# Semaphore waits, seeding and DMA issue order in the pipelined MLP/LoRA phase

A Trainium2 kernel in raw Bass, reviewed for correctness before it was run.

## The reference

~~~python
import numpy as np
import jax
import jax.numpy as jnp
def _softmax(x, axis=-1):
    return jax.nn.softmax(x, axis=axis)
def _gelu(x):
    return jax.nn.gelu(x, approximate=True)
def _silu(x):
    return jax.nn.silu(x)
def _sigmoid(x):
    return jax.nn.sigmoid(x)
def _layernorm(x, axis=-1, eps=1e-05):
    m = jnp.mean(x, axis=axis, keepdims=True)
    v = jnp.var(x, axis=axis, keepdims=True)
    return (x - m) / jnp.sqrt(v + eps)
def _scatter_add(tgt, idx, src, axis=0):
    return tgt.at[idx].add(src)
def _segment_sum(src, seg, n):
    return jax.ops.segment_sum(src, seg, n)
kernel_name = 'mk_sandwich_d1_jaxref_r8_29bc3e'
def setup_inputs(seed: int=0):
    np.random.seed(seed)
    _w = jnp.asarray
    def _L0_attn_setup():
        import jax, jax.numpy as jnp
        import numpy as np
        D_MODEL = 512
        D_XB = 128
        D_INNER = 512
        HEADDIM = 128
        DSTATE = 128
        NHEADS = D_INNER // HEADDIM
        DCONV = 4
        INTER = 1792
        EPS = 1e-05
        CHUNK = 128
        def rmsnorm(x, w):
            return x * jax.lax.rsqrt(jnp.mean(x * x, axis=-1, keepdims=True) + EPS) * w
        def silu(x):
            return x * jax.nn.sigmoid(x)
        def mamba2(x, w_in, conv_w, conv_b, A_log, D, dt_bias, w_out):
            B, L, _ = x.shape
            H, P, N = (NHEADS, HEADDIM, DSTATE)
            G = D_XB // P
            rep = H // G
            zxbcdt = x @ w_in.T
            z, xs, Bs, Cs, dt = jnp.split(zxbcdt, [D_INNER, D_INNER + D_XB, D_INNER + 2 * D_XB, 2 * D_INNER + 2 * D_XB], axis=-1)
            xBC = jnp.concatenate([xs, Bs, Cs], axis=-1)
            conv = jax.lax.conv_general_dilated(xBC.transpose(0, 2, 1), conv_w[:, None, :], (1,), [(DCONV - 1, 0)], feature_group_count=conv_w.shape[0])
            xBC = silu(conv.transpose(0, 2, 1) + conv_b)
            xs, Bs, Cs = jnp.split(xBC, [D_XB, 2 * D_XB], axis=-1)
            dt = jax.nn.softplus(dt + dt_bias)
            A = -jnp.exp(A_log)
            xh = jnp.repeat(xs.reshape(B, L, G, P), rep, axis=2)
            Bh = jnp.repeat(Bs.reshape(B, L, G, N), rep, axis=2)
            Ch = Cs.reshape(B, L, H, N)
            c, Q = (L // CHUNK, CHUNK)
            a = (dt * A).reshape(B, c, Q, H).transpose(0, 1, 3, 2)
            dtc = dt.reshape(B, c, Q, H).transpose(0, 1, 3, 2)
            Xc = xh.reshape(B, c, Q, H, P).transpose(0, 1, 3, 2, 4)
            Bc = Bh.reshape(B, c, Q, H, N).transpose(0, 1, 3, 2, 4)
            Cc = Ch.reshape(B, c, Q, H, N).transpose(0, 1, 3, 2, 4)
            cs = jnp.cumsum(a, axis=-1)
            tri = jnp.tril(jnp.ones((Q, Q), bool))
            Ldec = jnp.where(tri, jnp.exp(cs[..., :, None] - cs[..., None, :]), 0.0)
            Xdt = Xc * dtc[..., None]
            att = jnp.einsum('bchqn,bchkn->bchqk', Cc, Bc) * Ldec
            Yd = jnp.einsum('bchqk,bchkp->bchqp', att, Xdt)
            dec_end = jnp.exp(cs[..., -1:] - cs)
            states = jnp.einsum('bchq,bchqn,bchqp->bchpn', dec_end, Bc, Xdt)
            g = jnp.exp(cs[..., -1])
            def step(S, inp):
                gk, st = inp
                return (gk[:, :, None, None] * S + st, S)
            S0 = jnp.zeros((B, H, P, N), x.dtype)
            _, prev = jax.lax.scan(step, S0, (g.transpose(1, 0, 2), states.transpose(1, 0, 2, 3, 4)))
            prev = prev.transpose(1, 0, 2, 3, 4)
            Yo = jnp.einsum('bchqn,bchpn,bchq->bchqp', Cc, prev, jnp.exp(cs))
            Y = (Yd + Yo).transpose(0, 1, 3, 2, 4).reshape(B, L, H, P)
            Y = Y + D[:, None] * xh
            y = Y.reshape(B, L, D_INNER) * silu(z)
            return y @ w_out.T
        key = jax.random.key(seed)
        ks = jax.random.split(key, 10)
        B, L = (2, 256)
        proj_out = 2 * D_INNER + 2 * D_XB + NHEADS
        conv_dim = 2 * D_XB + D_INNER
        return {'hidden_states': jax.random.normal(ks[0], (B, L, D_MODEL), jnp.float32), 'w_in': jax.random.normal(ks[1], (proj_out, D_MODEL), jnp.float32) * 0.02, 'conv_w': jax.random.normal(ks[2], (conv_dim, DCONV), jnp.float32) * 0.1, 'conv_b': jnp.zeros((conv_dim,), jnp.float32), 'A_log': jnp.log(jnp.arange(1, NHEADS + 1, dtype=jnp.float32)), 'D': jnp.ones((NHEADS,), jnp.float32), 'dt_bias': jax.random.normal(ks[3], (NHEADS,), jnp.float32) * 0.1, 'w_out': jax.random.normal(ks[4], (D_MODEL, D_INNER), jnp.float32) * 0.02, 'ln1_w': jnp.ones((D_MODEL,), jnp.float32), 'ln2_w': jnp.ones((D_MODEL,), jnp.float32), 'gate_w': jax.random.normal(ks[5], (INTER, D_MODEL), jnp.float32) * 0.02, 'up_w': jax.random.normal(ks[6], (INTER, D_MODEL), jnp.float32) * 0.02, 'down_w': jax.random.normal(ks[7], (D_MODEL, INTER), jnp.float32) * 0.02}
    _L0_attn_in = _L0_attn_setup()
    def _L0_ffn_setup():
        import jax, jax.numpy as jnp
        import numpy as np
        B_, S, D_IN, D_OUT = (4, 256, 512, 512)
        N, RANK, ALPHA = (8, 16, 32)
        SCALE = ALPHA / RANK
        key = jax.random.key(seed)
        kx, ka, kb, kw, kbias = jax.random.split(key, 5)
        x = jax.random.normal(kx, (B_, S, D_IN), dtype=jnp.float32)
        lora_A = jax.random.normal(ka, (N, RANK, D_IN), dtype=jnp.float32) * (1.0 / np.sqrt(D_IN))
        lora_B = jax.random.normal(kb, (N, D_OUT, RANK), dtype=jnp.float32) * (1.0 / np.sqrt(RANK))
        W = jax.random.normal(kw, (D_OUT, D_IN), dtype=jnp.float32) * (1.0 / np.sqrt(D_IN))
        bias = jax.random.normal(kbias, (D_OUT,), dtype=jnp.float32) * 0.01
        lora_weights = jnp.full((N,), 1.0 / N, dtype=jnp.float32)
        return {'x': x, 'lora_A': lora_A, 'lora_B': lora_B, 'W': W, 'bias': bias, 'lora_weights': lora_weights}
    _L0_ffn_in = _L0_ffn_setup()
    _d = {'L0_attn_hidden_states': _L0_attn_in['hidden_states'], 'L0_attn_w_in': _L0_attn_in['w_in'], 'L0_attn_conv_w': _L0_attn_in['conv_w'], 'L0_attn_conv_b': _L0_attn_in['conv_b'], 'L0_attn_A_log': _L0_attn_in['A_log'], 'L0_attn_D': _L0_attn_in['D'], 'L0_attn_dt_bias': _L0_attn_in['dt_bias'], 'L0_attn_w_out': _L0_attn_in['w_out'], 'L0_attn_ln1_w': _L0_attn_in['ln1_w'], 'L0_attn_ln2_w': _L0_attn_in['ln2_w'], 'L0_attn_gate_w': _L0_attn_in['gate_w'], 'L0_attn_up_w': _L0_attn_in['up_w'], 'L0_attn_down_w': _L0_attn_in['down_w'], 'L0_ffn_lora_A': _L0_ffn_in['lora_A'], 'L0_ffn_lora_B': _L0_ffn_in['lora_B'], 'L0_ffn_W': _L0_ffn_in['W'], 'L0_ffn_bias': _L0_ffn_in['bias'], 'L0_ffn_lora_weights': _L0_ffn_in['lora_weights']}
    _x0 = _d['L0_attn_hidden_states']
    _d['L0_attn_hidden_states'] = jax.random.normal(jax.random.fold_in(jax.random.key(seed), 1), (2, 1024, 512), dtype=_x0.dtype)
    del _x0
    return _d
def reference(L0_attn_hidden_states, L0_attn_w_in, L0_attn_conv_w, L0_attn_conv_b, L0_attn_A_log, L0_attn_D, L0_attn_dt_bias, L0_attn_w_out, L0_attn_ln1_w, L0_attn_ln2_w, L0_attn_gate_w, L0_attn_up_w, L0_attn_down_w, L0_ffn_lora_A, L0_ffn_lora_B, L0_ffn_W, L0_ffn_bias, L0_ffn_lora_weights):
    def _L0_attn_ref(hidden_states, w_in, conv_w, conv_b, A_log, D, dt_bias, w_out, ln1_w, ln2_w, gate_w, up_w, down_w):
        import jax, jax.numpy as jnp
        import numpy as np
        D_MODEL = 512
        D_XB = 128
        D_INNER = 512
        HEADDIM = 128
        DSTATE = 128
        NHEADS = D_INNER // HEADDIM
        DCONV = 4
        INTER = 1792
        EPS = 1e-05
        CHUNK = 128
        def rmsnorm(x, w):
            return x * jax.lax.rsqrt(jnp.mean(x * x, axis=-1, keepdims=True) + EPS) * w
        def silu(x):
            return x * jax.nn.sigmoid(x)
        def mamba2(x, w_in, conv_w, conv_b, A_log, D, dt_bias, w_out):
            B, L, _ = x.shape
            H, P, N = (NHEADS, HEADDIM, DSTATE)
            G = D_XB // P
            rep = H // G
            zxbcdt = x @ w_in.T
            z, xs, Bs, Cs, dt = jnp.split(zxbcdt, [D_INNER, D_INNER + D_XB, D_INNER + 2 * D_XB, 2 * D_INNER + 2 * D_XB], axis=-1)
            xBC = jnp.concatenate([xs, Bs, Cs], axis=-1)
            conv = jax.lax.conv_general_dilated(xBC.transpose(0, 2, 1), conv_w[:, None, :], (1,), [(DCONV - 1, 0)], feature_group_count=conv_w.shape[0])
            xBC = silu(conv.transpose(0, 2, 1) + conv_b)
            xs, Bs, Cs = jnp.split(xBC, [D_XB, 2 * D_XB], axis=-1)
            dt = jax.nn.softplus(dt + dt_bias)
            A = -jnp.exp(A_log)
            xh = jnp.repeat(xs.reshape(B, L, G, P), rep, axis=2)
            Bh = jnp.repeat(Bs.reshape(B, L, G, N), rep, axis=2)
            Ch = Cs.reshape(B, L, H, N)
            c, Q = (L // CHUNK, CHUNK)
            a = (dt * A).reshape(B, c, Q, H).transpose(0, 1, 3, 2)
            dtc = dt.reshape(B, c, Q, H).transpose(0, 1, 3, 2)
            Xc = xh.reshape(B, c, Q, H, P).transpose(0, 1, 3, 2, 4)
            Bc = Bh.reshape(B, c, Q, H, N).transpose(0, 1, 3, 2, 4)
            Cc = Ch.reshape(B, c, Q, H, N).transpose(0, 1, 3, 2, 4)
            cs = jnp.cumsum(a, axis=-1)
            tri = jnp.tril(jnp.ones((Q, Q), bool))
            Ldec = jnp.where(tri, jnp.exp(cs[..., :, None] - cs[..., None, :]), 0.0)
            Xdt = Xc * dtc[..., None]
            att = jnp.einsum('bchqn,bchkn->bchqk', Cc, Bc) * Ldec
            Yd = jnp.einsum('bchqk,bchkp->bchqp', att, Xdt)
            dec_end = jnp.exp(cs[..., -1:] - cs)
            states = jnp.einsum('bchq,bchqn,bchqp->bchpn', dec_end, Bc, Xdt)
            g = jnp.exp(cs[..., -1])
            def step(S, inp):
                gk, st = inp
                return (gk[:, :, None, None] * S + st, S)
            S0 = jnp.zeros((B, H, P, N), x.dtype)
            _, prev = jax.lax.scan(step, S0, (g.transpose(1, 0, 2), states.transpose(1, 0, 2, 3, 4)))
            prev = prev.transpose(1, 0, 2, 3, 4)
            Yo = jnp.einsum('bchqn,bchpn,bchq->bchqp', Cc, prev, jnp.exp(cs))
            Y = (Yd + Yo).transpose(0, 1, 3, 2, 4).reshape(B, L, H, P)
            Y = Y + D[:, None] * xh
            y = Y.reshape(B, L, D_INNER) * silu(z)
            return y @ w_out.T
        res = hidden_states
        h = rmsnorm(hidden_states, ln1_w)
        h = res + mamba2(h, w_in, conv_w, conv_b, A_log, D, dt_bias, w_out)
        res = h
        h2 = rmsnorm(h, ln2_w)
        mlp = silu(h2 @ gate_w.T) * (h2 @ up_w.T) @ down_w.T
        return res + mlp
    def _L0_ffn_ref(x, lora_A, lora_B, W, bias, lora_weights):
        import jax, jax.numpy as jnp
        import numpy as np
        B_, S, D_IN, D_OUT = (4, 256, 512, 512)
        N, RANK, ALPHA = (8, 16, 32)
        SCALE = ALPHA / RANK
        h = jnp.einsum('bsd,nrd->nbsr', x, lora_A)
        coef = (SCALE * lora_weights)[:, None, None]
        lora_out = jnp.einsum('nbsr,nor->bso', h, lora_B * coef)
        base = jnp.einsum('bsd,od->bso', x, W) + bias
        return base + lora_out
    x = L0_attn_hidden_states
    x = x + _layernorm(_L0_attn_ref(_layernorm(x, axis=-1), L0_attn_w_in, L0_attn_conv_w, L0_attn_conv_b, L0_attn_A_log, L0_attn_D, L0_attn_dt_bias, L0_attn_w_out, L0_attn_ln1_w, L0_attn_ln2_w, L0_attn_gate_w, L0_attn_up_w, L0_attn_down_w), axis=-1)
    x = x + _layernorm(_L0_ffn_ref(_layernorm(x, axis=-1), L0_ffn_lora_A, L0_ffn_lora_B, L0_ffn_W, L0_ffn_bias, L0_ffn_lora_weights), axis=-1)
    return x
_drawn_inputs = setup_inputs
def setup_inputs(seed=0):
    import zlib
    import numpy as np
    out = dict(_drawn_inputs(seed))
    spreads = {'L0_attn_conv_b': (0.0, 0.8),
     'L0_attn_D': (1.0, 0.6),
     'L0_attn_ln1_w': (1.0, 0.6),
     'L0_attn_ln2_w': (1.0, 0.6),
     'L0_ffn_lora_weights': (0.125, 0.2)}
    factors = {'L0_attn_w_in': 8.0,
     'L0_attn_conv_w': 8.0,
     'L0_attn_A_log': 8.0,
     'L0_attn_dt_bias': 8.0,
     'L0_attn_w_out': 8.0,
     'L0_ffn_bias': 8.0,
     'L0_attn_gate_w': 64.0,
     'L0_attn_up_w': 64.0,
     'L0_attn_down_w': 64.0}
    for name, (base, spread) in spreads.items():
        noise = np.random.default_rng([zlib.crc32(name.encode()), seed]).standard_normal(out[name].shape)
        drawn = base * np.exp(spread * noise) if base else spread * noise
        out[name] = jnp.asarray(drawn.astype(out[name].dtype))
    for name, factor in factors.items():
        out[name] = (out[name] * factor).astype(out[name].dtype)
    return out
~~~

## The kernel before

This version failed with a data race:

~~~text
RaceCondition: Single-core race (core 0)
WRITE(m32) without proper synchronization with prior op READ(m32) which is DVE instruction #533, but this WRITE is only synchronized with DVE instructions through #532.
Prior Instruction I-6726 : DVE TensorTensor wait:S[m_hi_made]>=29 out=[dt.float32r@m_lo_set:[[1024, 128], [1, 512]]] in=[dt.float32@m32_set:[[512, 128], [1, 512]], dt.float32@m_hi_set:[[1024, 128], [1, 512]]] op=AluOpType.subtract  update:S[m_lo_made]++1
Current Instruction I-6738 : DVE TensorTensor wait:S[m_hi_made]>=29 out=[dt.float32@m32_set:[[512, 128], [1, 512]]] in=[dt.float32@p_u_set:[[512, 128], [1, 512]], dt.float32@g32_set:[[512, 128], [1, 512]]] op=AluOpType.mult  update:S[m_made]++1
~~~

Parts that the change does not touch are left out, as marked.

~~~python
from contextlib import ExitStack
import concourse.bass as bass
from concourse import mybir
F32 = mybir.dt.float32
F32R = mybir.dt.float32r
ALU = mybir.AluOpType
ACT = mybir.ActivationFunctionType
P = 128
EPS = 1e-5
BATCH, SEQ, D_MODEL = 2, 1024, 512
HEADS, STATE, TAPS = 4, 128, 4
D_INNER = 512
D_PROJ = 2 * D_INNER + 2 * P + HEADS
INTER = 1792
RANKS = 128
LORA_SCALE = 2.0
KD = D_MODEL // P
TILES = 4
BT = TILES * P
BLOCKS = BATCH * SEQ // BT
CPB = TILES // BATCH
CW = CPB * P
FT = INTER // P
ORDER = [b * CPB + c for c in range(CPB) for b in range(BATCH)]
CONV = 2 + HEADS
IN_GROUPS = [("dt", 2 * D_INNER + 2 * P, 0)] + \
# ... lines 27 to 29 left out
NG = len(IN_GROUPS)
IN_AT = [[0, 1], [2, 3], [4, 5], [6, 7], [8, 9], [10]]
EV_AT = [[0, 1], [2, 3], [4, 5], [6], [7, 8, 9], [10]]
CONV_AT = [[], [1], [2, 3], [4, 5], [6], []]
STEPS = TILES + 2
SEED = 2
class Signal:
    def __init__(self, nc, ctx, name, per, seeded=True):
        self.sem = ctx.enter_context(nc.semaphore(name))
# ... lines 39 to 42 left out
    def wait(self, engine, block, n=None):
        engine.wait_ge(self.sem, self.value(block, self.per if n is None else n))
    def seed(self, engine):
        engine.sem_inc(self.sem, self.base * self.per)
def waits_apart(engine, passed):
# ... lines 48 to 54 left out
def state_space_phase(nc, x, w_in, w_out, conv_w, conv_b, a_log, d_skip, dt_bias, ln1, h_scratch):
    with ExitStack() as ctx:
        def sb(name, shape, dt=F32):
            return ctx.enter_context(nc.sbuf_tensor(name, shape, dt))
        def psum(name):
            return ctx.enter_context(nc.psum_tensor(name, [P, 512], F32))
        def sig(name, per, seeded=True):
            return Signal(nc, ctx, name, per, seeded)
        NW = D_PROJ - HEADS
# ... lines 64 to 70 left out
        CX = CONV * BT
        cx = sb("cx", [P, 2 * CX])
        ZS = HEADS * BT
# ... lines 74 to 105 left out
        DH = TILES * HEADS
# ... lines 107 to 132 left out
        passed_pool, passed_vector = (ctx.enter_context(nc.semaphore(n)) for n in ("passed_pool", "passed_vector"))
# ... lines 134 to 148 left out
        @block.sync
        def _(sp):
            for t, src in ((ln1_sb, ln1), (cw_sb, conv_w), (cb_sb, conv_b), (head_sb, None)):
                if src is not None:
                    sp.dma_start(t[:], src).then_inc(par_in.sem, 16)
            for n, src in enumerate((a_log, d_skip, dt_bias)):
                sp.dma_start(head_sb[:, n, :], src).then_inc(par_in.sem, 16)
            def load(i, dst, signal):
                for b in range(BATCH):
                    src = x_blocks[b, bass.ds(i, 1)].rearrange("o p c d -> (o p) c d")
                    sp.dma_start(dst[:, b * CPB:(b + 1) * CPB, :], src).then_inc(signal.sem, 16)
            load(0, xin, x_in)
            for k in range(KD):
                sp.dma_start(cx[:, k * D_PROJ:(k + 1) * D_PROJ], w_in[k * P:(k + 1) * P, :]).then_inc(win_in.sem, 16)
            sp.dma_start(zs[:, 0:HEADS * D_MODEL].rearrange("p (h n) -> p h n", h=HEADS),
                         w_out.rearrange("(h p) n -> p h n", p=P)).then_inc(wout_in.sem, 16)
            load(0, xr, xr_in)
            def body(i, more):
                if more:
                    s["zt_ps"].wait(sp, i)
                    load(i + 1, xin, x_in)
                for q in range(TILES):
                    u = ORDER[q]
                    s["h_made"].wait(sp, i, q + 1)
                    sp.dma_start(h_scratch[bass.ds(i * TILES + u, 1)].rearrange("o p d -> (o p) d"),
                                 xr[:, u, :]).then_inc(h_out.sem, 16)
                h_out.wait(sp, i)
                if more:
                    load(i + 1, xr, xr_in)
# ... lines 178 to 181 left out
        def _(t):
            for v in pe.values():
                v.seed(t)
            def turn(j, first):
                if first is not None:
# ... lines 187 to 239 left out
            def back(i, q):
# ... lines 241 to 256 left out
                for h in range(HEADS):
                    for n, (l, r) in enumerate(split_passes(s_hi, s_lo, cp_hi, cp_lo)):
                        ins = nc.tensor.matmul(p_y[:, h * P:(h + 1) * P], l[:, h, :], r[:, h, :], start=False,
                                               stop=(h == HEADS - 1 and n == 2), skip_group_check=True)
                ins.then_inc(s["y_ps"].sem, 1)
            def output(i, q):
# ... lines 263 to 271 left out
            def body(i, more):
                for step in range(STEPS):
                    if step < TILES:
                        front(i, step, more)
                    if step == 0 and more:
                        turn(i + 1, 1)
                    if more:
# ... lines 279 to 292 left out
        def _(a):
            for v in act.values():
                v.seed(a)
            def turn(j):
                for u in range(TILES):
# ... lines 298 to 350 left out
            def body(i, more):
                for step in range(STEPS):
                    if step < TILES:
                        front(i, step)
                    if step == 0 and more:
                        turn(i + 1)
                    if more:
# ... lines 358 to 382 left out
        def _(g):
            for v in pool.values():
                v.seed(g)
            nc.gpsimd.memset(ident[:, :], 0.0).then_inc(mask_made.sem, 1)
            nc.gpsimd.memset(upper[:, :], 1.0).then_inc(mask_made.sem, 1)
# ... lines 388 to 466 left out
            def body(i, more):
                for step in range(STEPS):
                    if step < TILES:
                        front(i, step)
                    if step == 0 and more:
                        norm_scales(i + 1)
            consts.wait(g, 0, 5)
# ... lines 474 to 478 left out
        def _(v):
            for e in dve.values():
                e.seed(v)
            def norm(j):
                x_in.wait(v, j)
# ... lines 484 to 627 left out
            def body(i, more):
                for step in range(STEPS):
                    if step < TILES:
                        front(i, step)
                    if step == 0 and more:
                        norm(i + 1)
                        turn(i + 1)
# ... lines 635 to 658 left out
            nc.vector.tensor_tensor(wi_lo[:, :, :], wv[:, :, 0:NW], wi_hi[:, :, :].bitcast(F32), ALU.subtract)\
                .then_inc(w_lo_made.sem, 1)
            nc.vector.tensor_tensor(wdt[:, :, HEADS:], wv[:, :, NW:D_PROJ], wdt[:, :, 0:HEADS].bitcast(F32), ALU.subtract)\
                .then_inc(w_lo_made.sem, 1)
            nc.vector.tensor_tensor(flat(wo_lo[:, :, :]), zs[:, 0:HEADS * D_MODEL], flat(wo_hi[:, :, :].bitcast(F32)),
                                    ALU.subtract).then_inc(w_lo_made.sem, 1)
            turn(0)
            dt_start(0)
            neg_a_made.wait(v, 0, 1)
            dt_finish(0)
            dt_write(0)
            zeroed.wait(v, 0, 2)
            convolve(0, range(1, 1 + CONV))
            keep_history(0)
            with nc.vector.Fori(0, BLOCKS - 1) as i:
                body(i, True)
            body(BLOCKS - 1, False)
def mlp_phase(nc, x, ln2, gate, up, down, lora_a, lora_b, w_ffn, ffn_bias, lora_coef, h_scratch, out):
    with ExitStack() as ctx:
        def sb(name, shape, dt=F32):
            return ctx.enter_context(nc.sbuf_tensor(name, shape, dt))
        def psum(name):
            return ctx.enter_context(nc.psum_tensor(name, [P, 512], F32))
        def sig(name, per, seeded=True):
            return Signal(nc, ctx, name, per, seeded)
        D = D_MODEL
        PIECE = 2
        PIECES = FT // PIECE
        w_gu = sb("w_gu", [P, KD, 2, INTER])
        w_dn = sb("w_dn", [P, FT, D])
        gu_hi, gu_lo = sb("gu_hi", [P, 2, KD, 2, P], F32R), sb("gu_lo", [P, 2, KD, 2, P], F32R)
        dn_hi, dn_lo = sb("dn_hi", [P, 2, D], F32R), sb("dn_lo", [P, 2, D], F32R)
        ZT = KD * BT
        zt_hi, zt_lo = sb("zt2_hi", [P, 2 * ZT], F32R), sb("zt2_lo", [P, 2 * ZT], F32R)
        hz = sb("hz", [P, 2, D])
        g32, m32 = sb("g32", [P, BT]), sb("m32", [P, BT])
        m_hi, m_lo = sb("m_hi", [P, 2, BT], F32R), sb("m_lo", [P, 2, BT], F32R)
        hr = sb("hr", [P, TILES, D])
        x1 = sb("x1", [P, TILES, D])
        z3 = sb("z3", [P, D])
        z3t_hi, z3t_lo = sb("z3t_hi", [P, KD, P], F32R), sb("z3t_lo", [P, KD, P], F32R)
        fo = sb("fo", [P, D])
        we_hi, we_lo = sb("we_hi", [P, KD, D], F32R), sb("we_lo", [P, KD, D], F32R)
        bias = sb("bias", [P, D])
        ident = sb("ident2", [P, P])
        ln2_sb, coef = sb("ln2_sb", [P, KD]), sb("coef", [P, 1])
        mhalf = sb("mhalf2", [P, TILES])
        bn = sb("bn2", [P, 4, TILES, 6])
        mv = sb("mv2", [P, 4, TILES, 2])
        tmp = sb("tmp", [P, 4, 4, TILES])
        scl = sb("scl", [P, 4, 2, TILES])
        p_g, p_u, p_x, p_f = (psum(n) for n in ("p_g", "p_u", "p_x", "p_f"))
        p_m = [psum(f"p_m{u}") for u in range(TILES)]
        par_in, lora_in, wt_in = (sig(n, 1, False) for n in ("par2_in", "lora_in", "wt_in"))
        piece_in = [sig(f"piece_in{c}", 1, False) for c in range(PIECES)]
        hz_in = [sig(f"hz_in{n}", 16 * TILES // 2, False) for n in range(2)]
        hr_in, x1_in = sig("hr_in", 16, False), sig("x1_in", 32, False)
        out_done = sig("out_done", 16 * TILES)
        consts, ident_zero = sig("consts2", 1, False), sig("ident_zero", 1, False)
        w_scaled, lora_scaled, lora_ps, lora_added, we_hi_made, we_lo_made = (
            sig(n, 1, False) for n in ("w_scaled", "lora_scaled", "lora_ps", "lora_added", "we_hi_made", "we_lo_made"))
        pe = {n: sig(n, per) for n, per in dict(
            g_ps=FT, u_ps=FT, dn_ps=FT, z2_ps=TILES, z3_ps=TILES, f_ps=TILES).items()}
        act = {n: sig(n, per) for n, per in dict(
            silu_made=FT, m_hi_made=FT, gu_hi_made=FT, dn_hi_made=FT, z2_hi_made=TILES, z3_hi_made=TILES).items()}
        dve = {n: sig(n, per) for n, per in dict(
            m_made=FT, m_lo_made=FT, dn_lo_made=FT, z2_lo_made=TILES, z3_lo_made=TILES,
            bn_h=TILES, mv_h=TILES, z2_made=TILES,
            h2_made=TILES, bn_1=TILES, mv_1=TILES, n1_made=TILES, bn_2=TILES, mv_2=TILES, z3_made=TILES,
            f_made=TILES, bn_3=TILES, mv_3=TILES, n3_made=TILES).items()}
        pool = {n: sig(n, per) for n, per in dict(
            gu_lo_made=FT, st_h=3 * TILES, sc_h=TILES, st_1=3, sc_1=1, st_2=3, sc_2=1, st_3=3 * TILES, sc_3=TILES,
            x1_made=TILES, out_made=TILES).items()}
        s = {**pe, **act, **dve, **pool}
        passed_pool, passed_vector = (ctx.enter_context(nc.semaphore(n)) for n in ("passed_pool", "passed_vector"))
        block = ctx.enter_context(nc.Block())
        x_blocks = x.rearrange("(b i c p) d -> b i p c d", b=BATCH, i=BLOCKS, c=CPB)
        o_tiles = out.rearrange("(b i c p) d -> b i c p d", b=BATCH, i=BLOCKS, c=CPB)
        def zts(t, j, first, count):
            return t[:, bass.ds((j % 2) * ZT + first, count)]
        def zt_tile(t, j, u):
            return zts(t, j, 0, ZT).rearrange("p (k t) -> p k t", k=KD)[:, :, u * P:(u + 1) * P]
        Z3_AT = {3 + 2 * u: u for u in range(TILES)}
        F_AT = {4 + 2 * u: u for u in range(TILES)}
        END_AT = {5 + 2 * u: u for u in range(TILES)}
        LORA_AT = {2 + k: k for k in range(KD)}
        @block.sync
        def _(sp):
            def load_tile(j, u):
                if not (isinstance(j, int) and j == 0 and u < 2):
                    s["z2_ps"].wait(sp, j, u - 1)
                sp.dma_start(hz[:, u % 2, :], h_scratch[bass.ds(j * TILES + u, 1)].rearrange("o p d -> (o p) d"))\
                    .then_inc(hz_in[u % 2].sem, 16)
            def load_hr(j):
                sp.dma_start(hr[:, :, :], h_scratch[bass.ds(j * TILES, TILES)].rearrange("u p d -> p u d"))\
                    .then_inc(hr_in.sem, 16)
            def load_x1(j):
                for b in range(BATCH):
                    sp.dma_start(x1[:, b * CPB:(b + 1) * CPB, :], x_blocks[b, bass.ds(j, 1)].rearrange("o p c d -> (o p) c d"))\
                        .then_inc(x1_in.sem, 16)
            def store(t, u):
                s["out_made"].wait(sp, t, u + 1)
                sp.dma_start(o_tiles[u // CPB, bass.ds(t, 1), u % CPB].rearrange("o p d -> (o p) d"), fo[:, :])\
                    .then_inc(out_done.sem, 16)
            def load_piece(c):
                cols = slice(c * PIECE * P, (c + 1) * PIECE * P)
                for n, w in enumerate((gate, up)):
                    sp.dma_start(w_gu[:, :, n, cols], w[:, cols].rearrange("(k p) f -> p k f", p=P)).then_inc(piece_in[c].sem, 16)
                sp.dma_start(w_dn[:, c * PIECE:(c + 1) * PIECE, :],
                             down[cols, :].rearrange("(f p) d -> p f d", p=P)).then_inc(piece_in[c].sem, 16)
            sp.dma_start(ln2_sb[:, :], ln2).then_inc(par_in.sem, 16)
            load_tile(0, 0)
            load_tile(0, 1)
            load_piece(0)
            load_tile(0, 2)
            load_tile(0, 3)
            load_piece(1)
            for dst, src in ((z3, lora_a), (fo, lora_b), (coef, lora_coef), (bias, ffn_bias)):
                sp.dma_start(dst[:, :], src).then_inc(lora_in.sem, 16)
            sp.dma_start(x1[:, :, :], w_ffn.rearrange("(k p) o -> p k o", p=P)).then_inc(wt_in.sem, 16)
            for c in range(2, PIECES):
                load_piece(c)
            def body(j, tail, more):
                if tail:
                    s["x1_made"].wait(sp, j - 1)
                load_hr(j)
                for u in range(TILES):
                    if more:
                        load_tile(j + 1, u)
                    if tail:
                        store(j - 1, u)
                if not tail:
                    we_lo_made.wait(sp, 0, 1)
                load_x1(j)
            body(0, False, True)
            with nc.sync.Fori(1, BLOCKS - 1) as j:
                body(j, True, True)
            body(BLOCKS - 1, True, False)
            for u in range(TILES):
                store(BLOCKS - 1, u)
            out_done.wait(sp, BLOCKS - 1)
        @block.tensor
        def _(t):
            for v in pe.values():
                v.seed(t)
            def turn_z2(j, u):
                s["z2_made"].wait(t, j, u + 1)
                s["z2_lo_made"].wait(t, j, u)
                for k in range(KD):
                    ins = nc.tensor.transpose(p_x[:, k * P:(k + 1) * P], hz[:, u % 2, k * P:(k + 1) * P], ident[:, :])
                ins.then_inc(s["z2_ps"].sem, 1)
            def turn_z3(j, u, more):
                s["z3_made"].wait(t, j, u + 1)
                s["z3_lo_made"].wait(t, j, u)
                if more:
                    s["z2_lo_made"].wait(t, j + 2, u)
                for k in range(KD):
                    ins = nc.tensor.transpose(p_x[:, k * P:(k + 1) * P], z3[:, k * P:(k + 1) * P], ident[:, :])
                ins.then_inc(s["z3_ps"].sem, 1)
            def linear(j, u):
                s["z3_lo_made"].wait(t, j, u + 1)
                s["f_made"].wait(t, j, u)
                n = 0
                for k in range(KD):
                    for l, r in split_passes(z3t_hi, z3t_lo, we_hi, we_lo):
                        ins = nc.tensor.matmul(p_f[:, :], l[:, k, :], r[:, k, :], start=(n == 0), stop=(n == 3 * KD - 1))
                        n += 1
                ins.then_inc(s["f_ps"].sem, 1)
            def gate_up(j, f, which):
                n = 0
                bank = (p_g, p_u)[which]
                for k in range(KD):
                    for l, r in split_passes(gu_hi, gu_lo, zt_hi, zt_lo):
                        ins = nc.tensor.matmul(bank[:, :], l[:, f % 2, k, which, :], zts(r, j, k * BT, BT),
                                               start=(n == 0), stop=(n == 3 * KD - 1))
                        n += 1
                return ins
            def down_part(j, f):
                s["m_hi_made"].wait(t, j, f + 1)
                s["m_lo_made"].wait(t, j, f + 1)
                s["dn_hi_made"].wait(t, j, f + 1)
                s["dn_lo_made"].wait(t, j, f + 1)
                if f == 0:
                    s["h2_made"].wait(t, j - 1)
                for u in range(TILES):
                    for n, (l, r) in enumerate(split_passes(m_hi, m_lo, dn_hi, dn_lo)):
                        ins = nc.tensor.matmul(p_m[u][:, :], l[:, f % 2, u * P:(u + 1) * P], r[:, f % 2, :],
                                               start=(f == 0 and n == 0), stop=(f == FT - 1 and n == 2))
                ins.then_inc(s["dn_ps"].sem, 1)
            def body(j, tail, more):
                s["z2_lo_made"].wait(t, j)
                for f in range(FT):
                    s["gu_hi_made"].wait(t, j, f + 1)
                    s["gu_lo_made"].wait(t, j, f + 1)
                    s["silu_made"].wait(t, j, f)
                    gate_up(j, f, 0).then_inc(s["g_ps"].sem, 1)
                    s["m_made"].wait(t, j, f)
                    gate_up(j, f, 1).then_inc(s["u_ps"].sem, 1)
                    if f:
                        down_part(j, f - 1)
                    if not tail and f in LORA_AT:
                        k = LORA_AT[f]
                        lora_scaled.wait(t, 0, 1)
                        if k:
                            lora_added.wait(t, 0, k)
                        nc.tensor.matmul(p_f[:, :], z3[:, k * P:(k + 1) * P], fo[:, :], start=True, stop=True)\
                            .then_inc(lora_ps.sem, 1)
                    if tail and f in Z3_AT:
                        turn_z3(j - 1, Z3_AT[f], more)
                    if tail and f in F_AT:
                        linear(j - 1, F_AT[f])
                    if more and f in F_AT:
                        if tail:
                            s["z3_lo_made"].wait(t, j - 1, F_AT[f] + 1)
                        turn_z2(j + 1, F_AT[f])
                down_part(j, FT - 1)
            consts.wait(t, 0, 2)
            for u in range(TILES):
                turn_z2(0, u)
            body(0, False, True)
            with nc.tensor.Fori(1, BLOCKS - 1) as j:
                body(j, True, True)
            body(BLOCKS - 1, True, False)
            for u in range(TILES):
                turn_z3(BLOCKS - 1, u, False)
                linear(BLOCKS - 1, u)
        @block.scalar
        def _(a):
            for v in act.values():
                v.seed(a)
            def split_hi(j, f, done):
                cols = slice(f * P, (f + 1) * P)
                w_scaled.wait(a, 0, (f // PIECE + 1) * KD)
                s["u_ps"].wait(a, j, done)
                for w in range(2):
                    ins = nc.scalar.copy(gu_hi[:, f % 2, :, w, :], w_gu[:, :, w, cols])
                ins.then_inc(s["gu_hi_made"].sem, 1)
                s["dn_ps"].wait(a, j, done)
                nc.scalar.copy(dn_hi[:, f % 2, :], w_dn[:, f, :]).then_inc(s["dn_hi_made"].sem, 1)
# ... lines 898 to 906 left out
            def body(j, tail, more):
                for f in range(FT):
# ... lines 909 to 916 left out
                    elif more:
                        split_hi(j, 0, f)
                    if tail and f in Z3_AT:
                        turn_z3(j - 1, Z3_AT[f])
                    if more and f in F_AT:
                        turn_z2(j + 1, F_AT[f])
                    if not tail and f == FT - 3:
                        lora_added.wait(a, 0, KD)
                        nc.scalar.copy(we_hi[:, :, :], x1[:, :, :]).then_inc(we_hi_made.sem, 1)
# ... lines 926 to 936 left out
        def _(g):
            for v in pool.values():
                v.seed(g)
            nc.gpsimd.memset(mhalf[:, :], -0.5).then_inc(consts.sem, 1)
            nc.gpsimd.memset(ident[:, :], 0.0).then_inc(ident_zero.sem, 1)
# ... lines 942 to 996 left out
            def body(j, tail, more):
                for f in range(FT):
                    if tail:
                        if f == 0:
                            norm_1(j - 1)
                        if f == 1:
                            first_sum(j - 1)
                        if f == 2:
                            norm_2(j - 1)
                        if f in F_AT:
                            norm_3(j - 1, F_AT[f])
                        if f in END_AT:
                            end(j - 1, END_AT[f])
                    if more and f in Z3_AT:
                        norm_h(j + 1, Z3_AT[f])
                    if f < FT - 1:
                        split_lo(j, f + 2, f + 1)
                    elif more:
                        split_lo(j, FT + 1, 0)
            norm_h(0, 0)
            norm_h(0, 1)
            split_lo(0, 1, 0)
            norm_h(0, 2)
            norm_h(0, 3)
            body(0, False, True)
            with nc.gpsimd.Fori(1, BLOCKS - 1) as j:
                body(j, True, True)
            body(BLOCKS - 1, True, False)
            last = BLOCKS - 1
            norm_1(last)
            first_sum(last)
            norm_2(last)
            for u in range(TILES):
                norm_3(last, u)
                end(last, u)
        @block.vector
        def _(v):
            for e in dve.values():
                e.seed(v)
            def stats(src, row, u, bn_sig, mv_sig, j):
                nc.vector.bn_stats(bn[:, row, u, :], src).then_inc(bn_sig.sem, 1)
                bn_sig.wait(v, j, u + 1)
                waits_apart(v, passed_vector)
                nc.vector.bn_aggr(mv[:, row, u, :], bn[:, row, u, :]).then_inc(mv_sig.sem, 1)
            def scaled(dst, src, row, u):
                return nc.vector.tensor_scalar(dst, src, scl[:, row, 0, u:u + 1], scl[:, row, 1, u:u + 1], ALU.mult, ALU.add)
            def scale_weights(c):
                piece_in[c].wait(v, 0, 48)
                par_in.wait(v, 0, 16)
                cols = slice(c * PIECE * P, (c + 1) * PIECE * P)
                for k in range(KD):
                    nc.vector.tensor_scalar(w_gu[:, k, :, cols], w_gu[:, k, :, cols], ln2_sb[:, k:k + 1], None, ALU.mult)\
                        .then_inc(w_scaled.sem, 1)
            def split_lo(j, n, f):
                s["dn_hi_made"].wait(v, j, n)
                nc.vector.tensor_tensor(dn_lo[:, f % 2, :], w_dn[:, f, :], dn_hi[:, f % 2, :].bitcast(F32), ALU.subtract)\
                    .then_inc(s["dn_lo_made"].sem, 1)
            def norm_h(j, u):
                hz_in[u % 2].wait(v, j, 16 * (u // 2 + 1))
                s["sc_h"].wait(v, j - 1, u + 1)
                stats(hz[:, u % 2, :], H, u, s["bn_h"], s["mv_h"], j)
            def make_z2(j, u):
                s["sc_h"].wait(v, j, u + 1)
                nc.vector.tensor_scalar(hz[:, u % 2, :], hz[:, u % 2, :], scl[:, H, 0, u:u + 1], None, ALU.mult)\
                    .then_inc(s["z2_made"].sem, 1)
            def turn_z2(j, u):
                s["z2_hi_made"].wait(v, j, u + 1)
                nc.vector.tensor_tensor(zt_tile(zt_lo, j, u), p_x[:, :].rearrange("p (k t) -> p k t", k=KD),
                                        zt_tile(zt_hi, j, u).bitcast(F32), ALU.subtract).then_inc(s["z2_lo_made"].sem, 1)
            def sums(j):
                hr_in.wait(v, j)
                s["dn_ps"].wait(v, j)
                s["sc_1"].wait(v, j - 1)
                for u in range(TILES):
                    nc.vector.tensor_tensor(hr[:, u, :], p_m[u][:, :], hr[:, u, :], ALU.add).then_inc(s["h2_made"].sem, 1)
                for u in range(TILES):
                    s["h2_made"].wait(v, j, u + 1)
                    stats(hr[:, u, :], N1, u, s["bn_1"], s["mv_1"], j)
            def first_norm(j):
                s["sc_1"].wait(v, j)
                for u in range(TILES):
                    scaled(hr[:, u, :], hr[:, u, :], N1, u).then_inc(s["n1_made"].sem, 1)
            def second_stats(j):
                s["sc_2"].wait(v, j - 1)
                for u in range(TILES):
                    s["x1_made"].wait(v, j, u + 1)
                    stats(x1[:, u, :], N2, u, s["bn_2"], s["mv_2"], j)
            def make_z3(j, u):
                s["sc_2"].wait(v, j)
                s["z3_ps"].wait(v, j, u)
                scaled(z3[:, :], x1[:, u, :], N2, u).then_inc(s["z3_made"].sem, 1)
            def turn_z3(j, u):
                s["z3_hi_made"].wait(v, j, u + 1)
                nc.vector.tensor_tensor(z3t_lo[:, :, :].rearrange("p k t -> p (k t)"), p_x[:, :],
                                        z3t_hi[:, :, :].rearrange("p k t -> p (k t)").bitcast(F32), ALU.subtract)\
                    .then_inc(s["z3_lo_made"].sem, 1)
            def linear(j, u):
                s["f_ps"].wait(v, j, u + 1)
                out_done.wait(v, j, 16 * u)
                nc.vector.tensor_tensor(fo[:, :], p_f[:, :], bias[:, :], ALU.add).then_inc(s["f_made"].sem, 1)
                s["f_made"].wait(v, j, u + 1)
                s["sc_3"].wait(v, j - 1, u + 1)
                stats(fo[:, :], N3, u, s["bn_3"], s["mv_3"], j)
            def last_norm(j, u):
                s["sc_3"].wait(v, j, u + 1)
                scaled(fo[:, :], fo[:, :], N3, u).then_inc(s["n3_made"].sem, 1)
            def body(j, tail, more):
                for f in range(FT):
                    if tail and f == 0:
                        sums(j - 1)
                    s["u_ps"].wait(v, j, f + 1)
                    s["silu_made"].wait(v, j, f + 1)
                    s["m_hi_made"].wait(v, j, f)
                    nc.vector.tensor_tensor(m32[:, :], p_u[:, :], g32[:, :], ALU.mult).then_inc(s["m_made"].sem, 1)
                    s["m_hi_made"].wait(v, j, f + 1)
                    nc.vector.tensor_tensor(m_lo[:, f % 2, :], m32[:, :], m_hi[:, f % 2, :].bitcast(F32), ALU.subtract)\
                        .then_inc(s["m_lo_made"].sem, 1)
                    if f < FT - 1:
                        split_lo(j, f + 2, f + 1)
                    elif more:
                        split_lo(j, FT + 1, 0)
                    if not tail:
                        if f % PIECE == 0 and f // PIECE + 1 < PIECES:
                            scale_weights(f // PIECE + 1)
                        if f in LORA_AT:
                            k = LORA_AT[f]
                            lora_ps.wait(v, 0, k + 1)
                            wt_in.wait(v, 0, 16)
                            nc.vector.tensor_tensor(x1[:, k, :], p_f[:, :], x1[:, k, :], ALU.add).then_inc(lora_added.sem, 1)
                        if f == FT - 2:
                            we_hi_made.wait(v, 0, 1)
                            nc.vector.tensor_tensor(we_lo[:, :, :], x1[:, :, :], we_hi[:, :, :].bitcast(F32), ALU.subtract)\
                                .then_inc(we_lo_made.sem, 1)
                    if tail:
                        if f == 0:
                            first_norm(j - 1)
                        if f == 1:
                            second_stats(j - 1)
                        if f == 2:
                            make_z3(j - 1, 0)
                        if f in Z3_AT:
                            turn_z3(j - 1, Z3_AT[f])
                        if f in F_AT:
                            linear(j - 1, F_AT[f])
                            if F_AT[f] + 1 < TILES:
                                make_z3(j - 1, F_AT[f] + 1)
                        if f in END_AT:
                            last_norm(j - 1, END_AT[f])
                    if more:
                        if f + 1 in Z3_AT:
                            norm_h(j + 1, Z3_AT[f + 1])
                        if f in Z3_AT:
                            make_z2(j + 1, Z3_AT[f])
                        if f in F_AT:
                            turn_z2(j + 1, F_AT[f])
            norm_h(0, 0)
            norm_h(0, 1)
            scale_weights(0)
            make_z2(0, 0)
            make_z2(0, 1)
            turn_z2(0, 0)
            split_lo(0, 1, 0)
            turn_z2(0, 1)
            for u in range(2, TILES):
                norm_h(0, u)
                make_z2(0, u)
                turn_z2(0, u)
            lora_in.wait(v, 0, 64)
            nc.vector.tensor_scalar(fo[:, :], fo[:, :], coef[:, :], LORA_SCALE, ALU.mult, ALU.mult).then_inc(lora_scaled.sem, 1)
            body(0, False, True)
            with nc.vector.Fori(1, BLOCKS - 1) as j:
                body(j, True, True)
            body(BLOCKS - 1, True, False)
            last = BLOCKS - 1
            sums(last)
            first_norm(last)
            second_stats(last)
            for u in range(TILES):
                make_z3(last, u)
                turn_z3(last, u)
                linear(last, u)
                last_norm(last, u)
def kernel(**inputs):
    import numpy as np
    import concourse.bacc as _bacc
    from concourse.bass_utils import run_bass_kernel_spmd as _run
    a = {k.replace("L0_attn_", "").replace("L0_ffn_", "ffn_"): np.asarray(v) for k, v in inputs.items()}
    columns = lambda w, n: w.reshape(n, P).T
    every = lambda w: np.broadcast_to(w, (P, w.size))
    arrays = {
        "x": a["hidden_states"].reshape(BATCH * SEQ, D_MODEL),
        "w_in": a["w_in"].T,
        "w_out": a["w_out"].T,
        "conv_w": a["conv_w"].reshape(CONV, P, TAPS).transpose(1, 0, 2),
        "conv_b": columns(a["conv_b"], CONV),
        "a_log": every(a["A_log"]), "d_skip": every(a["D"]), "dt_bias": every(a["dt_bias"]),
        "ln1": columns(a["ln1_w"], KD), "ln2": columns(a["ln2_w"], KD),
        "gate": a["gate_w"].T, "up": a["up_w"].T, "down": a["down_w"].T,
        "lora_a": a["ffn_lora_A"].reshape(RANKS, D_MODEL),
        "lora_b": a["ffn_lora_B"].transpose(0, 2, 1).reshape(RANKS, D_MODEL),
        "w_ffn": a["ffn_W"].T,
        "ffn_bias": every(a["ffn_bias"]),
        "lora_coef": np.repeat(a["ffn_lora_weights"], RANKS // a["ffn_lora_weights"].size).reshape(RANKS, 1),
    }
    nc = _bacc.Bacc("TRN2", target_bir_lowering=False, num_devices=1)
    arrays = {n: np.ascontiguousarray(v) for n, v in arrays.items()}
    aps = {n: nc.dram_tensor(n, v.shape, F32, kind="ExternalInput").ap() for n, v in arrays.items()}
    h_scratch = nc.dram_tensor("h_scratch", (BLOCKS * TILES, P, D_MODEL), F32, kind="Internal").ap()
    out = nc.dram_tensor("out", (BATCH, SEQ, D_MODEL), F32, kind="ExternalOutput").ap()
    sandwich_program(nc, h_scratch=h_scratch, out=out.rearrange("b s d -> (b s) d"), **aps)
    r = _run(nc, [arrays], core_ids=[0])
    return r.results[0]["out"]
~~~

## The change

The second phase overlaps the gate/up/down matmuls of block j with the layer norms and LoRA-folded linear layer of block j-1, and with the normalisation and transposes of block j+1. This version orders the reuse of `m32` on the Vector engine. It gives `out_done` its starting value, as the other seeded signals have. It also issues the `hz` tile loads one step ahead of the output stores, so that the sync queue feeds block j+1 while block j-1 is still being written out.

~~~diff
--- before.py
+++ after.py
@@ -765,8 +765,9 @@
                 for n, w in enumerate((gate, up)):
                     sp.dma_start(w_gu[:, :, n, cols], w[:, cols].rearrange("(k p) f -> p k f", p=P)).then_inc(piece_in[c].sem, 16)
                 sp.dma_start(w_dn[:, c * PIECE:(c + 1) * PIECE, :],
                              down[cols, :].rearrange("(f p) d -> p f d", p=P)).then_inc(piece_in[c].sem, 16)
+            out_done.seed(sp)
             sp.dma_start(ln2_sb[:, :], ln2).then_inc(par_in.sem, 16)
             load_tile(0, 0)
             load_tile(0, 1)
             load_piece(0)
@@ -781,11 +782,13 @@
             def body(j, tail, more):
                 if tail:
                     s["x1_made"].wait(sp, j - 1)
                 load_hr(j)
+                if more:
+                    load_tile(j + 1, 0)
                 for u in range(TILES):
-                    if more:
-                        load_tile(j + 1, u)
+                    if more and u + 1 < TILES:
+                        load_tile(j + 1, u + 1)
                     if tail:
                         store(j - 1, u)
                 if not tail:
                     we_lo_made.wait(sp, 0, 1)
@@ -1106,8 +1109,9 @@
                         sums(j - 1)
                     s["u_ps"].wait(v, j, f + 1)
                     s["silu_made"].wait(v, j, f + 1)
                     s["m_hi_made"].wait(v, j, f)
+                    s["m_lo_made"].wait(v, j, f)
                     nc.vector.tensor_tensor(m32[:, :], p_u[:, :], g32[:, :], ALU.mult).then_inc(s["m_made"].sem, 1)
                     s["m_hi_made"].wait(v, j, f + 1)
                     nc.vector.tensor_tensor(m_lo[:, f % 2, :], m32[:, :], m_hi[:, f % 2, :].bitcast(F32), ALU.subtract)\
                         .then_inc(s["m_lo_made"].sem, 1)
~~~

## The check

The check is the build for the chip, then a run in the instruction-level simulator with its race detector on. The run must end, and the outputs must be finite and agree with the reference within bounds. The ways it can end:

A. it passes
B. a data race: two accesses to the same memory (SBUF, PSUM or DRAM) that nothing orders, a PSUM bank conflict among them
C. a semaphore race: a wait that different increments can meet, or an increment or clear that is not ordered with a wait and can change what the wait sees
D. deadlock or hang: instructions wait on each other for ever, whether the build finds the cycle, the simulator stops, or the run times out
E. NaN or inf turns up in an output or on the way
F. wrong values: finite, but they differ from the reference by more than the check allows
G. a read of memory that was never written or still holds another tile's data, or an access out of bounds
H. the build refuses the kernel: no space, an operand or instruction that the hardware rules do not allow, or a check of the builder such as low-precision accumulation
I. the chip stops the program with an error

## The review, before the run

**`m32`.** The Vector engine writes it (mult). ACT reads it into `m_hi`, and the Vector engine reads it again for `m_lo`. The Trainium skill's VectorE page says that the pipeline drain does not make same-engine dependences safe, and the reported race is of that kind. The mult now waits for `m_hi_made(j, f)` (ACT's read) and `m_lo_made(j, f)` (its own read). Assuming `Signal` counts (SEED + block)·per + n, which the reported `>=29` fits, block 0 asks for 28+f. At f=0 the seed of 28 meets it. At f=1 it needs 29, which the earlier `m_lo` supplies. The producer precedes the wait in program order, so there is no cycle.

**`out_done`.** per = 64, so `linear(0, 0)` waits for 128. The new `out_done.seed(sp)` supplies exactly 2·64. `linear(j, u)` wants 16u more, which is store u-1. Each store waits for `out_made`, which follows that `linear`, so only one store is in flight and no partial DMA count can meet a wait. The last wait is 384 = 128 + 4·64. The skill's DMA page asks for a semaphore that is zero at its first DMA use. This one starts at 128, a multiple of 16, and the seed precedes every store both in sync order and through the DVE wait.

**Sync order in `body(j, True, True)`.** It is load 0, load 1, store 0, load 2, store 1, load 3, store 2, store 3.
- DVE runs `norm_h(j+1, 1)` at f=4, and `out_made` for u=0 comes at f=5. Load 1 must therefore precede store 0, and now it does.
- Load 2 waits for `z2_ps(j+1, 1)` (PE f=4) and follows store 0 (f=5). It is needed at f=6.
- Load 3 follows store 1 (f=7) and `z2_ps(j+1, 2)` (PE f=6). It is needed at f=8.
- `linear` at f=6, 8, 10 needs stores 0, 1, 2, released at f=5, 7, 9.
- Load 0 follows `x1_made(j-1)` at Pool f=1 and is needed at f=2.

**`hz` reuse.** `z2_ps.wait(sp, j, u - 1)` with u=0 gives the previous block's third transpose, the last reader of slot 0. With u=1 it gives the fourth.

**Other buffers found safe.**
- `hr`: reloaded after `x1_made(j-1)`; `sums` waits for `hr_in`.
- `x1`: reloaded after all four `out_made`, or after `we_lo_made` in block 0.
- `fo`: the DVE overwrite waits for `out_done`; the earlier LoRA use is closed by `lora_ps`.
- `z3`: guarded by `z3_ps`. `z3t_lo`: DVE has already waited for `f_ps` of the previous tile.
- `bn`, `mv`: `sc_h`, `sc_1`, `sc_2`, `sc_3` of the previous block are waited for; `bn_sig` separates `bn_stats` from `bn_aggr`.
- `p_x`: z2 and z3 transposes alternate and wait for each other's `*_lo_made`. `p_m`: `h2_made(j - 1)`. `p_f`: `lora_added`, then `f_made`. `p_u`: `m_made`.
- `dn_lo`, `m_lo`: ordered through ACT's `dn_ps` wait in `split_hi`; the visible call `split_hi(j, 0, f)` at f=13 fits this.

**Tail.** `body(3, True, False)` finishes stores for block 2 and loads `x1` for block 3. The final stores interleave with `linear(3, u)` without a cycle. `dn_hi_made` and `gu_hi_made` get 14 increments per block, counting the one made ahead.

**Shapes and numerics.** LoRA folding gives [d, o] from `z3` slices and `fo`. The gate/up and down operand layouts match. Three-pass hi/lo products should stay close to fp32. The change adds no tile; visible SBUF is about 200 KiB per partition.

**Least trust.** The Pool and ACT bodies of blocks 1 to 3 (`norm_1`, `first_sum`, `norm_2`, `norm_3`, `end`, `turn_z3`) are hidden. The reported race was at f=1 of block 0, so no run shown reached them. The seeded DMA semaphore comes next.

A 64%, B 12%, C 4%, D 6%, E 1%, F 9%, G 1%, H 2%, I 1%

Forecast: A

## The result

The version passed the check.

## Why

The run before decides one place, and counting the printed code decides two more, taking it that Pool's hidden `end` raises `out_made` after `last_norm` has written the tile. The rest is shown only by the pass.

**`m32`.** The report names a DVE subtract that reads `m32` and a later DVE mult that overwrites it. Both wait for `m_hi_made` at 29. The subtract's own start needed that value, so meeting it again says nothing about whether the subtract has finished.

If values are (SEED + block)·per + n, which the printed 29 fits, then 29 = 2·14 + 1. The subtract is the f=0 trip of block 0 and the mult is the f=1 trip. The added line `s["m_lo_made"].wait(v, j, f)` asks at f=1 for 29 on `m_lo_made`, which that subtract supplies on completion. At f=0 of a later block it asks for the total left by the block before.

Asking for `f + 1` would have hung the engine. The wait would stand before the only subtract that could raise the count (not run).

**`out_done`.** It is made seeded, with per = 64, so `out_done.wait(v, j, 16 * u)` in `linear(0, 0)` asks for 128. Without `out_done.seed(sp)` the count stays at 0. The DVE wait stands before the write of `fo`, and the first store waits for `out_made`, which comes after that. DVE would wait for a store that waits for DVE (not run; the earlier run stopped at the race in block 0). With the seed, sixteen stores of 16 give 128 + 256 = 384, which is what the last wait asks for.

**Sync queue order.** In DVE code, `norm_h(j+1, 1)` at f=4 stands before `last_norm(j-1, 0)` at f=5. In the old sync code, `store(j-1, 0)` stood before `load_tile(j+1, 1)`. The store waits for `out_made`, which Pool raises at f=5 in `end`. DVE at f=4 would wait for a load held behind that store (not run).

The new order puts load u+1 before store u:

- Load 2 follows store 0 (f=5) and is needed at f=6.
- Load 3 follows store 1 (f=7) and is needed at f=8.

Issuing the loads earlier does not overwrite live `hz` data, because `s["z2_ps"].wait(sp, j, u - 1)` still names the last transpose that read the slot.

**Store and reuse of `fo`.** `linear(j, u)` waits for 16·u of the block's stores, and each store waits for that tile's `out_made`. Only one store is in flight, so no partial DMA count can meet the wait.

**What is not settled.** No run takes out the seed or the load order alone. The bodies of Pool's `end`, `norm_1`, `norm_2` and `norm_3`, of ACT's `turn_z3`, and of `Signal.value` are left out. That they are ordered rightly rests on the pass. The margin of the numerical comparison is not shown.

## On a chip

The Trainium skill's DMA page says that a DMA semaphore must be 0 at its first DMA use, while `out_done.seed(sp)` puts `out_done` at 128 by this counting before the first store. The simulator accepted this, and nothing shown runs it on a chip.

## The review in hindsight

The forecast was right. The deciding step was the trip-by-trip trace of the sync queue: "Load 1 must therefore precede store 0, and now it does." Together with the count that "supplies exactly 2·64" it closed the two hangs that the earlier run had never reached. The `m_lo_made` count at f=1 closed the reported race.

One small flaw is real. The review says the reported race "is of that kind" after a general remark on same-engine dependences, without noting that the page it cites measured reads after writes, while the report shows a write after a read. The report itself was the better evidence: it says the write is "only synchronized with DVE instructions through #532". The review also did not say plainly that the version before would by its count have hung in block 1 once the race was mended (not run).

Naming the hidden Pool and ACT bodies as the least trusted place was fair. Most lines left out of the second phase are theirs.

## What to carry to other kernels

When a scratch tile is rewritten on each trip, look for a wait on the completion of every reader, including readers on the writing engine itself. A wait whose threshold an earlier reader already needed to start does not cover that reader's end. When a race in the first block is mended, count the waits of the later blocks as well, since the run stopped before reaching them. For a semaphore that gates buffer reuse after a DMA, wait for full multiples of 16 and check that no second DMA on the same semaphore can fill the count early.
